# A change to a kernel

A Trainium2 kernel in raw Bass for eight cores. Each change is traced through the code before it is run; then its result is given, and at the end why.

## The inputs

From the reference program:

~~~python
kernel_name = 'mk_adj_preln_d1_adj_r2_325dd4'
~~~

The reference program's inputs, by name, type and shape, before any split over the cores:

~~~text
x: float32 [128, 120, 512]
adj: float32 [120, 120]
L0_gnn_W1: float32 [512, 128]
L0_gnn_b1: float32 [128]
L0_gnn_W2: float32 [128, 512]
L0_gnn_b2: float32 [512]
L0_gnn_g_w: float32 [128, 120]
L0_gnn_g_b: float32 [128]
L0_gnn_th_w: float32 [128, 120]
L0_gnn_th_b: float32 [128]
L0_gnn_ph_w: float32 [128, 120]
L0_gnn_ph_b: float32 [128]
L0_gnn_wo_w: float32 [120, 128]
L0_gnn_wo_b: float32 [120]
L0_gnn_bn_gamma: float32 [120]
L0_gnn_bn_beta: float32 [120]
L0_gnn_bn_mean: float32 [120]
L0_gnn_bn_var: float32 [120]
~~~

## The kernel

This version passes the check below. Parts that the changes do not touch are left out, as marked.

~~~python
import itertools
from contextlib import ExitStack
import numpy as np
import concourse.bass as bass
from concourse import mybir
from concourse.alu_op_type import AluOpType as ALU
F32, F32R = mybir.dt.float32, mybir.dt.float32r
ACT = mybir.ActivationFunctionType
AX = mybir.AxisListType.X
# ... lines 10 to 15 stand in the diff
STEPS = N - 2
FACTORS = 7
LEAF = 15
LEAF_AT = LEAF + 1
SWEEP_AT = LEAF_AT + 24
SLOTS = 12
SCHEDULE = (("D Lk", "X2", "S", "rS A1", "", "dp Lmax", "", "c", "cL", "e2", "t3 rE", "dlt"),
            ("", "", "", "", "den", "", "", "rden", "ns", "o", "nf o2", "thr rc2"))
LATE = ("D", "Lk", "X2")
LATE_FROM = 76
SWEEPS = 48
TRIED_FIRST, TRIED, TRIED_LAST = 10, 16, 8
TRIED_MOST = max(TRIED_FIRST, TRIED, TRIED_LAST)
REFINE, LEAF_REFINE = (1, 3), 2
RUN = 15
RUNS = N // RUN
EPS = 2.0 ** -24
LN_EPS = 1e-5
BN_EPS = 1e-5
def shape_constants():
    p = np.arange(P)[:, None]
    n = np.arange(N)[None, :]
    parts = {
        "ident": p == np.arange(P)[None, :],
        "ones": np.ones((P, P)),
# ... lines 41 to 54 left out
class Chain:
    def __init__(self, engine, sem):
        self.engine, self.sem, self.n = engine, sem, 0
# ... lines 58 to 60 left out
    def wait(self, back=0):
        if self.n > back:
            self.engine.wait_ge(self.sem, self.n - back)
    def link(self, ins):
        self.mark(ins)
        self.wait()
# ... lines 67 to 70 left out
def gnn_block(nc, x, adj, W1, b1, W2, b2, g_w, g_b, th_w, th_b, ph_w, ph_b, wo_w, wo_b,
              bn_gamma, bn_beta, bn_mean, bn_var, consts, out):
    _, at = shape_constants()
    with ExitStack() as ctx:
# ... lines 75 to 78 left out
        def sem(name):
            return ctx.enter_context(nc.semaphore(name))
        bank = [ctx.enter_context(nc.psum_tensor(f"bank{i}", [P, 512], F32)) for i in range(8)]
# ... lines 82 to 84 left out
        ident, ones, above = (const(k) for k in ("ident", "ones", "above"))
        last, index, row_no, frac, spread, tiny = (
            const(k) for k in ("last", "index", "row", "frac", "spread", "tiny"))
        w1_sb = sb("w1_sb", P, DC, HID)
        w2_sb = sb("w2_sb", P, D)
        b2_row = sb("b2_row", 1, D)
        b2_all = sb("b2_all", P, D)
        b1_col = sb("b1_col", P, 1)
        gwb = sb("gwb", P, N1)
        thb = sb("thb", P, N1)
        phb = sb("phb", P, N1)
        wo_sb = sb("wo_sb", P, HID)
        bn = sb("bn", P, 8)
        bnw = sb("bnw", P, 8)
        woS = sb("woS", P, HID)
# ... lines 100 to 102 left out
        id1 = sb("id1", P, N1)
# ... lines 104 to 109 left out
        F = sb("F", P, 3 * (STEPS + 2) + 1)
# ... lines 111 to 167 left out
        PP = sb("PP", P, RUN + 1, 2 * RUNS)
        rP = sb("rP", P, RUN + 1, 2 * RUNS)
# ... lines 170 to 183 left out
        Y = sb("Y", P, BATCH * HID)
        yb = sb("yb", P, 2, HID)
# ... lines 186 to 194 left out
        w2H = sbr("w2H", P, D)
        w2L = sbr("w2L", P, D)
        fw = sb("fw", P, 3, HID)
        fwH = sbr("fwH", P, 3, HID)
        fwL = sbr("fwL", P, 3, HID)
# ... lines 200 to 216 left out
        s_setv = sem("setup_on_dve")
        s_ls = sem("leaf_sign_ready")
        s_bn = sem("batch_norm_ready")
# ... lines 220 to 232 left out
        s_colp = sem("column_half_updated")
        s_col = sem("column_updated")
        s_pg = sem("p_ready")
        s_qg = sem("q_ready")
        s_row = sem("update_rows")
        s_xrow = sem("update_x_rows")
        s_rx = sem("x_rows_copied")
        s_Aq = sem("matrix_half_updated")
        s_A = sem("matrix_updated")
        s_end = sem("first_entry")
        s_T = sem("tridiagonal_row_ready_and_spread")
        s_V = sem("reflectors_ready")
        s_G = sem("reflector_dots")
        s_L = sem("reflector_factor_ready")
        s_pw = sem("power_product")
        s_pc = sem("power_copied")
        s_Q = sem("transform_ready")
        s_lw = sem("leaf_square_ready")
        s_ln = sem("leaf_normalised_and_squared")
        s_lr = sem("leaf_root_ready")
        s_leaf = sem("leaf_step")
        s_lm = sem("leaf_entry_before_last_ready")
        s_ld = sem("leaf_entries_multiplied")
        s_dp = sem("leaf_mean_ready")
# ... lines 257 to 262 stand in the diff
        s_lp = sem("sweeps_joined_on_dve")
        s_lq = sem("sweeps_joined_on_pe")
        s_tb = sem("leaf_results_turned_and_spread")
        s_lam = sem("largest_eigenvalue_spread")
        s_ind = sem("shifts_compared")
        s_cs = sem("shifts_counted")
        s_xl = [sem("x_loaded_0"), sem("x_loaded_1")]
        s_ysum = sem("row_sum_ready")
        s_ymean = sem("row_mean_ready")
        s_yrelu = sem("relu_ready")
        s_ysq = sem("square_sum_ready")
        s_yrstd = sem("rstd_ready")
        s_ytr = sem("relu_transposed")
        s_yev = sem("relu_transpose_copied")
        s_ymm = sem("first_product")
        s_pool = sem("pool_step")
        s_act = sem("act_step")
        s_fold = sem("folded_weights_ready")
        s_fp = sem("weights_turned_and_copied")
        s_ur = sem("vectors_turned_and_multiplied")
        s_hmm = sem("h_product")
        s_h = sem("h_ready")
        s_yb = sem("first_product_fetched")
        s_omm = sem("out_product")
# ... lines 287 to 321 left out
        def _(sp):
            sp.dma_start(A0[0:N, :], adj).then_inc(s_adj, 16)
            sp.dma_start(C[:, :], consts).then_inc(s_adj, 16)
            for i, v in enumerate((bn_gamma, bn_beta, bn_mean, bn_var, wo_b)):
                sp.dma_start(bn[0:N, i:i + 1], column(v, N)).then_inc(s_w, 16)
            sp.dma_start(b1_col[:, :], column(b1, HID)).then_inc(s_w, 16)
            for t, w, b in ((gwb, g_w, g_b), (thb, th_w, th_b), (phb, ph_w, ph_b)):
                sp.dma_start(t[:, 0:N], w).then_inc(s_w, 16)
                sp.dma_start(t[:, N:N1], column(b, HID)).then_inc(s_w, 16)
            sp.dma_start(wo_sb[0:N, :], wo_w).then_inc(s_w, 16)
            sp.dma_start(w1_sb[:, :, :], W1.rearrange("(c p) h -> p c h", p=P)).then_inc(s_w, 16)
            sp.dma_start(w2_sb[:, :], W2).then_inc(s_w, 16)
            sp.dma_start(b2_row[:, :], b2.rearrange("(o d) -> o d", o=1)).then_inc(s_w, 16)
# ... lines 335 to 343 left out
            for b in range(2, BATCH):
# ... lines 345 to 354 left out
            for b in range(2, BATCH):
                store(b - 2, b % 2)
                load_res(b, b % 2, True)
            for par in range(2):
                store(BATCH - 2 + par, par)
            for par in range(2):
                sp.wait_ge(s_st[par], 16 * (BATCH // 2))
        @block.vector
        def _(dve):
# ... lines 364 to 382 left out
            ch.mark(dve.tensor_copy(unit, ident[0:N, 0:N - 1][:, ::-1]))
            ch.mark(dve.tensor_reduce(col[0:N, 0:1], A, AX, ALU.add))
            ch.link(TT(L1[0:N, :], A, ident[0:N, 0:N], ALU.mult))
            ch.link(dve.tensor_reduce(col[0:N, 1:2], L1[0:N, :], AX, ALU.add))
            ch.link(TT(col[0:N, 2:3], col[0:N, 0:1], col[0:N, 1:2], ALU.subtract))
# ... lines 388 to 390 left out
            TS(L2[0:N, :], ident[0:N, 0:N], col[0:N, 7:8], None, ALU.mult).then_inc(s_setv, 1)
            ch.link(STT(out=L1[0:N, :], in0=ident[0:N, 0:N], scalar=col[0:N, 3:4], in1=A,
# ... lines 393 to 398 left out
            ch.link(TT(LQ[0:N, 0:N], bank[1][0:N, 0:N], LQ[0:N, 0:N], ALU.add))
            A1 = LQ[0:N, 0:N]
            ch.link(STT(out=A1, in0=A1, scalar=0.5, in1=ident[0:N, 0:N], op0=ALU.mult, op1=ALU.subtract))
# ... lines 402 to 604 left out
                ch.mark(STT(out=Q, in0=Q, scalar=-1e25, in1=pick, op0=ALU.max, op1=ALU.mult))
                yield
                ch.mark(STT(out=B, in0=B, scalar=-1e25, in1=pick, op0=ALU.max, op1=ALU.mult))
                yield
                ch.wait(back=1)
                ch.mark(dve.tensor_reduce(dn, Q, AX, ALU.add))
                yield
                ch.wait(back=1)
                ch.mark(dve.tensor_reduce(up, B, AX, ALU.add))
                yield
                ch.mark(TS(al, a, lam, None, ALU.subtract))
                yield
                ch.wait(back=1)
                ch.mark(dve.reciprocal(ev[:, 4, 0:n - 1], dn[:, 0:n - 1]))
                yield
                ch.mark(dve.reciprocal(ev[:, 3, 1:n], up[:, 1:n]))
                yield
            def runs_begin():
                ch.mark(dve.tensor_copy(NE[:, 0, :], nE2[:, 0:N]))
                ch.mark(dve.tensor_copy(NE[:, 1, 1:N], nE2[:, 1:N][:, ::-1]))
                ch.mark(dve.memset(NE[:, 1, 0:1], 0.0))
                ch.mark(dve.memset(ZZ[:, 0:2, :, :], 0.0))
                ch.mark(dve.memset(RR[:, :, 0:1], 1.0))
# ... lines 628 to 634 stand in the diff
                    return t.rearrange("p g (b i) -> p (g b) i", i=RUN)[:, :, i].unsqueeze(2).broadcast_to([P, 2 * RUNS, 2])
                ch.mark(TT(zs_[:, 0, :, :], ZZ[:, 0, :, :], at_(NE, 0), ALU.mult))
                for i in range(RUN):
                    if i == 0:
                        ch.wait(back=1)
                    else:
                        ch.wait()
                    ch.mark(TT(zt[:, :, :], ZZ[:, i + 1, :, :], at_(DD, i), ALU.mult))
                    if i + 1 < RUN:
                        ch.mark(TT(zs_[:, (i + 1) % 2, :, :], ZZ[:, i + 1, :, :], at_(NE, i + 1), ALU.mult))
                    ch.wait(back=1 if i + 1 < RUN else 0)
                    ch.mark(TT(ZZ[:, i + 2, :, :], zt[:, :, :], zs_[:, i % 2, :, :], ALU.add))
                ch.wait()
                ends = ZZ[:, RUN:RUN + 2, :, :].rearrange("p i (g b) v -> p i g b v", g=2)
                ch.mark(dve.reciprocal(rr[:, :], ends[:, 0, :, 0, 0]))
                ch.wait()
                ch.mark(STT(out=RR[:, :, 1], in0=rr[:, :], scalar=1e30, in1=ends[:, 1, :, 0, 0], op0=ALU.min, op1=ALU.mult))
                ch.wait()
                for b in range(1, RUNS - 1):
                    ch.mark(TT(ry[:, 0, :, :], ends[:, :, :, b, 0], RR[:, :, b].unsqueeze(1).broadcast_to([P, 2, 2]), ALU.mult))
                    ch.wait()
                    ch.mark(TT(ry[:, 1, :, :], ry[:, 0, :, :], ends[:, :, :, b, 1], ALU.add))
                    ch.wait()
                    ch.mark(dve.reciprocal(rr[:, :], ry[:, 1, 0, :]))
                    ch.wait()
                    ch.mark(STT(out=RR[:, :, b + 1], in0=rr[:, :], scalar=1e30, in1=ry[:, 1, 1, :], op0=ALU.min, op1=ALU.mult))
                    ch.wait()
# ... lines 662 to 668 stand in the diff
                def run_view(v):
                    return v.rearrange("p (b i) -> p b i", i=RUN)
                up, dn, ru, rd = (ev[:, i, 0:N] for i in range(1, 5))
                for g, q, r in ((0, dn, rd), (1, up[:, ::-1], ru[:, ::-1])):
                    ch.mark(STT(out=run_view(q), in0=side(rP, g, 0), scalar=1e25, in1=side(PP, g, 1), op0=ALU.min, op1=ALU.mult))
                    ch.mark(STT(out=run_view(r), in0=side(rP, g, 1), scalar=1e25, in1=side(PP, g, 0), op0=ALU.min, op1=ALU.mult))
            def twisted(ch, n, e, an, refine, al, ends_too):
                _, up, dn, ru, rd, z = (ev[:, i, 0:n] for i in range(6))
                ch.wait()
                gam, oh2 = ev[:, 6, 0:n], ev[:, 7, 0:n]
                cum = ev[:, 6, 1:n + 1]
                gs, yt, yb, Pd, Pu = (XB[:, i, 0:n] for i in range(5))
                FD, FU = XB[:, 5, 1:n + 1], XB[:, 6, 0:n]
                if ends_too:
                    ch.mark(dve.reciprocal(rd[:, n - 1:n], dn[:, n - 1:n]))
                    yield
                    ch.mark(dve.reciprocal(ru[:, 0:1], up[:, 0:1]))
                    yield
                ch.mark(TT(gam, dn, up, ALU.add))
                yield
                ch.wait()
                ch.mark(TT(gs, gam, al, ALU.subtract))
                yield
# ... lines 692 to 896 left out
            def begin_part(k, i):
                if (k, i) >= held[0] and next(begin, None) == "turn":
                    turns.append(k if i < 2 else k + 1)
                    held[0] = turns[-1], SLOTS - 3
# ... lines 901 to 969 left out
                did("S", dve.tensor_reduce(S, L0, AX, ALU.add))
            lc = Chain(dve, s_leaf)
            begin, held = leaf_begin(), [(LEAF_AT, SLOTS // 2)]
# ... lines 973 to 1051 left out
            ch.link(TT(TR[0:1, 1:1 + STEPS], TR[0:1, 1:1 + STEPS], xy[0:1, :], ALU.mult))
# ... lines 1053 to 1056 left out
            TT(V[0:N, :], ident[0:N, 1:N - 1][:, ::-1], V[0:N, :], ALU.subtract).then_inc(s_V, 1)
            dve.wait_ge(s_T, 2)
            ch.link(dve.tensor_copy(T[:, :], bank[3][:, 0:2 * N + 1]))
            VV = bank[2][0:STEPS, 0:STEPS]
            dve.wait_ge(s_G, 1)
            ch.link(TT(VL[0:STEPS, :], VV, ident[0:STEPS, 0:STEPS], ALU.mult))
            ch.link(dve.tensor_reduce(dg[0:STEPS, 0:1], VL[0:STEPS, :], AX, ALU.add))
            ch.link(dve.reciprocal(dg[0:STEPS, 1:2], dg[0:STEPS, 0:1]))
            ch.link(TS(dg[0:STEPS, 2:3], dg[0:STEPS, 1:2], -2.0, None, ALU.mult))
# ... lines 1066 to 1082 left out
            def leaf_signs():
# ... lines 1084 to 1298 left out
                lc.wait()
                lc.mark(TS(fac, fac, -1.0, None, ALU.add))
                yield
                lc.wait()
                lc.mark(TS(fac, fac, nz, 1.0, ALU.mult, ALU.add))
                yield
                lc.wait()
                dve.tensor_tensor(lf[:, 500:501], sgnS, fac, ALU.mult).then_inc(s_ls, 1)
                yield
            beside = itertools.chain(late_sweeps(), leaf_signs())
            for _ in bisect(ch, 2, N, a, e, an, bank[2][:, 0:1]):
                next(beside, None)
            for _ in beside:
                pass
            runs_begin()
            is_low, is_high, centre, quarter, reach_, step_, middle, move, below_ = (bi[:, i:i + 1] for i in range(14, 23))
            ch.mark(TT(is_high, is_high, is_low, ALU.subtract))
            ch.mark(TS(quarter, w, 0.25, None, ALU.mult))
            ch.mark(STT(out=centre, in0=w, scalar=0.5, in1=lo, op0=ALU.mult, op1=ALU.add))
            ch.wait(back=2)
            ch.mark(TS(is_low, is_high, 0.5, None, ALU.mult))
            ch.wait()
            ch.mark(STT(out=lam, in0=is_low, scalar=w, in1=centre, op0=ALU.mult, op1=ALU.add))
            ch.mark(TT(is_high, is_high, is_high, ALU.mult))
# ... lines 1323 to 1329 stand in the diff
            ch.wait()
            ch.mark(TS(negative, ev[:, 2, 0:N], 0.0, None, ALU.is_lt))
            ch.mark(TT(reach_, reach_, reach_, ALU.mult))
            ch.wait(back=1)
            ch.link(dve.tensor_reduce(below_, negative, AX, ALU.add))
            ch.link(TS(below_, below_, row_no, None, ALU.is_le))
            ch.link(TS(below_, below_, -2.0, 1.0, ALU.mult, ALU.add))
            ch.mark(STT(out=middle, in0=below_, scalar=step_, in1=centre, op0=ALU.mult, op1=ALU.add))
            for _ in twisted(ch, N, e, an, REFINE[0], DD[:, 0, :], False):
                pass
            ch.link(TT(move, lam, middle, ALU.subtract))
# ... lines 1341 to 1347 stand in the diff
            dve.wait_ge(s_setv, 5)
            dve.wait_ge(s_ls, 2)
            in_half = {}
            def done(name, ins):
                ch.mark(ins)
                in_half[name] = ch.n
            def need(*names):
                dve.wait_ge(s_v, max(in_half[name] for name in names))
            ch.wait()
            done("gaps", TS(dAB, dAB, lam, None, ALU.subtract))
            done("masses", dve.tensor_reduce(sgn[:, 0:8], al.rearrange("p (c i) -> p c i", i=LEAF), AX, ALU.add))
            done("ends_A", TT(zAB[:, 0, :], ec[:, 0:7, LEAF - 1], zc[:, 0:7, LEAF - 2], ALU.mult))
            need("gaps")
            done("rgaps", dve.reciprocal(dAB, dAB))
            done("ends_B", TT(zAB[:, 1, :], eN[:, 1:8, 0], zc[:, 1:8, 1], ALU.mult))
            need("masses")
            done("mass", dve.tensor_tensor_scan(sgn[:, 8:16], sgn[:, 0:8], sgn[:, 0:8], 0.0, ALU.add, ALU.bypass))
            done("turned", TT(cz, cz, zc[:, 1:8, 0], ALU.mult))
            need("rgaps", "ends_B")
            done("ends", TT(zAB, zAB, dAB, ALU.mult))
            need("mass")
            done("inA", TS(ia[:, 0, :], sgn[:, 8:15], half, None, ALU.is_gt))
            need("turned")
# ... lines 1371 to 1419 left out
            TS(dgs[0:N, :], ident[0:N, 0:N], t0[0:N], None, ALU.mult).then_inc(s_setv, 1)
            dve.wait_ge(s_ur, 4)
            STT(out=uiT[0:N, :], in0=bank[2][0:N, 0:N], scalar=t0[0:N], in1=ident[0:N, 0:N], op0=ALU.mult,
# ... lines 1423 to 1426 left out
            ch.mark(dve.tensor_copy(fw[0:N1, 2, 0:N], bank[5][0:N1, 0:N]))
            ch.mark(dve.tensor_copy(woU[:, :], bank[5][:, 128:128 + N]))
            ch.wait(back=1)
            ch.mark(upper(fwH[0:N1, 2, 0:N], fw[0:N1, 2, 0:N]))
            ch.wait()
            lower(fwL[0:N1, 2, 0:N], fw[0:N1, 2, 0:N], fwH[0:N1, 2, 0:N]).then_inc(s_fold, 1)
            def keep_out(b, par):
# ... lines 1434 to 1436 left out
                TT(outA[0:N, :], bank[1][0:N, :], b2_all[0:N, :], ALU.add).then_inc(s_o, 1)
# ... lines 1438 to 1440 left out
                upper(outH[0:N1, par, :], outA[0:N1, :]).then_inc(s_oh, 1)
# ... lines 1442 to 1444 left out
            def lower_psi_g(b, par):
                dve.wait_ge(s_ps, b + 1)
                lower(psiL[0:N1, par, :], bank[2][0:N1, 0:HALF], psiH[0:N1, par, :]).then_inc(s_psl, 1)
# ... lines 1448 to 1497 left out
            for b in range(1, BATCH - 1):
                turn(b, b % 2)
            turn(BATCH - 1, 1, more=False)
            sums(BATCH - 1, 1)
            lower_probs(BATCH - 1, 1)
            residual(BATCH - 1, 1)
        @block.scalar
        def _(act):
            RX = bank[6], bank[1]
            def p_term(k):
# ... lines 1508 to 1511 left out
                act.activation(RPS[0:n, k % 2, 0:n], bank[0][0:n, 0:n], ACT.Copy,
                               scale=F[0:n, 3 * k + 3:3 * k + 4]).then_inc(s_rx, 1)
            def x_term(k):
# ... lines 1515 to 1517 left out
                act.activation(RXS[0:n, k % 2, 0:n], RX[k % 2][0:n, 0:n], ACT.Copy,
                               scale=qg[0:n, k:k + 1]).then_inc(s_rx, 1)
# ... lines 1520 to 1522 left out
            def leaf_normal(s):
                act.wait_ge(s_leaf, rS_done[s])
                act.activation(lf[:, 48:48 + LEAF], REC[:, s + 1, 16:16 + LEAF], ACT.Copy, scale=rS).then_inc(s_ln, 1)
                act.wait_ge(s_dp, s + 1)
                act.activation(lf[:, 96:96 + LEAF], REC[:, s, 0:LEAF], ACT.Square, scale=-1.0,
                               bias=dp).then_inc(s_ln, 1)
            def leaf_sign(s):
                act.wait_ge(s_leaf, t3_done[s])
                act.activation(sd, t3, ACT.Sign, bias=tiny[0:1])
            def leaf_root(s):
                act.wait_ge(s_lw, s + 1)
                act.activation(root, dlt, ACT.Sqrt, scale=dlt, bias=e2).then_inc(s_lr, 1)
            def leaf_entries(s):
                act.wait_ge(s_lb, 2 * s + 1)
                act.activation(d_m, dlt, ACT.Identity, scale=2.0, bias=d_l).then_inc(s_lm, 1)
                act.wait_ge(s_lm, s + 1)
                act.activation(dd, d_m, ACT.Abs, scale=d_l).then_inc(s_ld, 1)
            for k in range(STEPS):
                act.wait_ge(s_dx, k + 1)
                act.activation(sq[0:N - 1 - k, k:k + 1], bank[3][0:N - 1 - k, 3:4], ACT.Sqrt,
                               scale=4.0).then_inc(s_sq, 1)
# ... lines 1544 to 1560 left out
            act.activation(VT[0:STEPS, :], bank[6][0:STEPS, 0:N][:, ::-1], ACT.Copy)
            act.activation(WT[0:STEPS, :], bank[6][0:STEPS, 0:N], ACT.Copy).then_inc(s_pc, 1)
            act.wait_ge(s_pw, 2)
            act.activation(PT[0:STEPS, 0, :], bank[2][0:STEPS, 128:128 + STEPS], ACT.Copy).then_inc(s_pc, 1)
            for j in range(FACTORS):
                act.wait_ge(s_pw, j + 3)
                if j < FACTORS - 1:
                    act.activation(WT[0:STEPS, :], bank[6][0:STEPS, 0:N], ACT.Copy)
                    act.activation(PW[0:STEPS, 1 - j % 2, :], bank[2][0:STEPS, 0:STEPS], ACT.Copy)
                    act.activation(PT[0:STEPS, 1 - j % 2, :], bank[2][0:STEPS, 128:128 + STEPS],
                                   ACT.Copy).then_inc(s_pc, 1)
                else:
                    act.activation(WT[0:STEPS, :], bank[6][0:STEPS, 0:N][:, ::-1], ACT.Copy,
                                   scale=dg[0:STEPS, 2:3]).then_inc(s_pc, 1)
            act.wait_ge(s_pw, FACTORS + 3)
            act.activation(QT[0:N, :], bank[5][0:N, 0:N], ACT.Copy).then_inc(s_Q, 1)
# ... lines 1577 to 1581 left out
            def row_sum(b, par):
# ... lines 1583 to 1585 left out
                act.activation(scr[0:N, :], xin[0:N, par, :], ACT.Copy,
                               accum_out=st[0:N, par, 0:1]).then_inc(s_ysum, 1)
            def relu_squares(b, par):
# ... lines 1589 to 1591 left out
                act.activation(rl[0:N, par, :], xin[0:N, par, :], ACT.Relu,
                               bias=st[0:N, par, 1:2]).then_inc(s_yrelu, 1)
                act.wait_ge(s_ysum, b + 1)
                if b >= 2:
                    act.wait_ge(s_pool, b + POOL0 - 1)
                act.activation(scr[0:N, :], xin[0:N, par, :], ACT.Square, bias=st[0:N, par, 1:2],
                               accum_out=st[0:N, par, 2:3]).then_inc(s_ysq, 1)
            def keep_relu_t(b, par):
                act.wait_ge(s_ytr, b + 1)
                if b >= 2:
                    act.wait_ge(s_ymm, b - 1)
                act.activation(rlT[:, par, :, :], bank[7][:, 0:DC * N].rearrange("p (c n) -> p c n", c=DC),
                               ACT.Copy).then_inc(s_yev, 1)
            def keep_first(b, par):
                act.wait_ge(s_ymm, b + 1)
                act.wait_ge(s_yrstd, b + 1)
                act.activation(Y[0:N, b * HID:(b + 1) * HID], bank[1][0:N, 0:HID], ACT.Copy,
                               scale=st[0:N, par, 5:6]).then_inc(s_act, 1)
            def ln_turn(k, par):
                if 0 <= k < BATCH:
                    keep_first(k, par)
                if k + 3 < BATCH:
                    row_sum(k + 3, 1 - par)
                if -2 <= k < BATCH - 2:
# ... lines 1616 to 1633 stand in the diff
            act.activation(Yt[0:N, :], bank[1][0:N, 0:N], ACT.Copy).then_inc(s_ur, 1)
            act.wait_ge(s_ur, 3)
            act.activation(UR[0:N, :], bank[2][0:N, 0:N], ACT.Copy).then_inc(s_ur, 1)
            def stage1(b, par):
                act.wait_ge(s_hmm, b + 1)
                if b >= 2:
                    act.wait_ge(s_omm, b - 1)
                act.activation(hTH[:, par, :], bank[1][:, 0:N], ACT.Relu, bias=b1_col[:, :])
                act.activation(hT[:, par, :], bank[1][:, 0:N], ACT.Relu, bias=b1_col[:, :]).then_inc(s_h, 1)
            def stage1b(b, par):
                act.wait_ge(s_psmm, b + 1)
                if b >= 2:
                    act.wait_ge(s_fmm, b - 1)
                act.activation(psiH[0:N1, par, :], bank[2][0:N1, 0:HALF], ACT.Copy).then_inc(s_ps, 1)
                act.wait_ge(s_gtmm, b + 1)
                if b >= 2:
                    act.wait_ge(s_fin, b - 1)
                act.activation(gTH[:, par, :, :], bank[3][:, 0:2 * N].rearrange("p (m n) -> p m n", m=2),
                               ACT.Copy).then_inc(s_gt, 1)
            def softmax(b, par):
                if b >= 1:
                    act.wait_ge(s_pn, 2 * b)
                    act.wait_ge(s_rs, b)
                for c in range(DC):
                    if c % 2 == 0:
                        act.wait_ge(s_mx, 2 * b + c // 2 + 1)
                    act.activation(pr[:, c, :], bank[4 + c // 2][:, HALF * (c % 2):HALF * (c % 2 + 1)],
                                   ACT.Exp, bias=nmax[:, par, c:c + 1],
                                   accum_out=ssum[:, par, c:c + 1]).then_inc(s_exp, 1)
            def stage2(b, par):
                if b >= 1:
                    act.wait_ge(s_fin, b)
                for m in range(2):
                    act.wait_ge(s_ptmm, 2 * b + m + 1)
                    act.activation(prH[:, m, :], bank[6 + m][:, :], ACT.Copy).then_inc(s_pt, 1)
# ... lines 1669 to 1677 left out
            for b in range(1, BATCH - 1):
                turn(b, b % 2)
            turn(BATCH - 1, 1, more=False)
            stage2(BATCH - 1, 1)
        @block.gpsimd
        def _(pool):
# ... lines 1684 to 1720 left out
                    pool.wait_ge(s_dp, s + 1)
                    pool.wait_ge(s_lb, 2 * s)
                    pool.tensor_tensor(d_l, dp, base, ALU.add).then_inc(s_lb, 1)
                elif s < SWEEPS:
                    pool.wait_ge(s_ns, s + 1)
                    pool.wait_ge(s_lb, 2 * s + 1)
                    pool.tensor_tensor(base, base, ns, ALU.subtract).then_inc(s_lb, 1)
            x_factor(0)
            for k in range(STEPS):
                c = slice(k, k + 1)
                m = N - 1 - k
                if k >= 1:
                    update(k - 1)
                pool.wait_ge(s_sb, k + 1)
                pool.wait_ge(s_rv, k + 1)
                pool.tensor_tensor(gam[0:m, c], SB[0:m, c], rv[0:m, c], ALU.mult).then_inc(s_gr, 1)
                pool.wait_ge(s_gr, 2 * k + 1)
                pool.tensor_tensor(gr[0:m, c], gam[0:m, c], rv[0:m, c], ALU.mult).then_inc(s_gr, 1)
                if k >= SWEEP_AT:
                    leaf_entry(k - SWEEP_AT)
            update(STEPS - 1)
            for half_sweep in range(STEPS - SWEEP_AT, 2 * SWEEPS):
                leaf_entry(half_sweep)
# ... lines 1744 to 1749 stand in the diff
                    pool.wait_ge(s_ysq, b - 1)
                pool.tensor_tensor(st[0:N, par, 1:2], st[0:N, par, 0:1], bi[0:N, 9:10],
                                   ALU.mult).then_inc(s_ymean, 1)
# ... lines 1753 to 1767 stand in the diff
            pool.wait_ge(s_bn, 1)
# ... lines 1769 to 1778 stand in the diff
                    pool.wait_ge(s_ptmm, 2 * b)
                for c in range(0, DC, DC // 2):
                    half_ = slice(c, c + DC // 2)
                    pool.tensor_tensor(prn[:, half_, :], pr[:, half_, :],
                                       rsum[:, par, half_].unsqueeze(2).broadcast_to([P, DC // 2, HALF]),
                                       ALU.mult).then_inc(s_pn, 1)
            def fetch(b, par):
                pool.wait_ge(s_act, b + 1)
                if b >= 2:
                    pool.wait_ge(s_hmm, b - 1)
                pool.tensor_copy(yb[0:N, par, :], Y[0:N, b * HID:(b + 1) * HID]).then_inc(s_yb, 1)
            def lower_out(b, par):
                pool.wait_ge(s_oh, b + 1)
                pool.tensor_tensor(outL[0:N1, par, :], outA[0:N1, :], outH[0:N1, par, :].bitcast(F32),
                                   ALU.subtract).then_inc(s_ol, 1)
            fetch(0, 0)
            fetch(1, 1)
            lower_out(0, 0)
            fetch(2, 0)
            lower_out(1, 1)
            normalise(0, 0)
            for b in range(2, BATCH - 2):
                fetch(b + 1, (b + 1) % 2)
                lower_out(b, b % 2)
                normalise(b - 1, (b - 1) % 2)
            fetch(BATCH - 1, 1)
            for b in (BATCH - 2, BATCH - 1):
                lower_out(b, b % 2)
                normalise(b - 1, (b - 1) % 2)
            normalise(BATCH - 1, 1)
        @block.tensor
        def _(pe):
# ... lines 1811 to 1813 left out
            mm(bank[0][0:N, 0:1], A0[0:N, :], ones[0:N, 0:1], start=True, stop=True).then_inc(s_setp, 1)
            pe.wait_ge(s_setv, 2)
            mm(bank[0][0:N, 0:N], ones[0:N, 0:N], L2[0:N, :], start=True, stop=True).then_inc(s_setp, 1)
            pe.wait_ge(s_setv, 3)
            pe.transpose(bank[1][0:N, 0:N], LQ[0:N, 0:N], ident[0:N, 0:N]).then_inc(s_setp, 1)
# ... lines 1819 to 1821 left out
            def count_shifts(call, n, to):
                pe.wait_ge(s_ind, call)
                mm(to[0:n], CC[0:N, 0:n], ones[0:N, 0:1], start=True, stop=True).then_inc(s_cs, 1)
            def spread_leaf():
                pe.wait_ge(s_lt, 2)
                mm(turned[:, 16:16 + 2 * LEAF + 1], ones[0:1, :], LR[0:1, :], start=True, stop=True).then_inc(s_lt, 1)
            def turn_leaf():
                pe.wait_ge(s_setv, 4)
                for i in range(3):
                    l_ = pe.transpose(turned[0:1, 64 + 16 * i:64 + 16 * i + LEAF], lv[0:LEAF, i:i + 1],
                                      ident[0:LEAF, 0:LEAF])
                l_.then_inc(s_tb, 1)
            def rows(k):
# ... lines 1835 to 1838 left out
                mm(bank[0][0:n, 0:n], spread(F[0:n, 3 * k + 4:3 * k + 5], n), ident[0:n, 0:n], start=True,
                   stop=True).then_inc(s_row, 1)
            def x_rows(k):
# ... lines 1842 to 1844 left out
                mm(RX[k % 2][0:n, 0:n], spread(F[0:n, 3 * k + 3:3 * k + 4], n), ident[0:n, 0:n], start=True,
                   stop=True).then_inc(s_xrow, 1)
            for k in range(STEPS):
# ... lines 1848 to 1860 left out
                if k == LEAF_AT - 1:
                    mm(turned[0:1, 0:1], LQ[0:N, N - 1:N], ident[0:N, N - 1:N], start=True, stop=True).then_inc(s_lt, 1)
# ... lines 1863 to 1870 left out
                mm(bank[5][0:m, k:k + 1], spread(cols[0:m, k:k + 1] if k >= 1 else LQ[0:m, m - 1:m], m), ident[0:m, m - 1:m], start=True,
# ... lines 1872 to 1874 left out
            mm(bank[3][0:1, 16:17], LQ[0:N, N - 1:N], ident[0:N, N - 1:N], start=True, stop=True).then_inc(s_end, 1)
            pe.wait_ge(s_T, 1)
            mm(bank[3][:, 0:2 * N + 1], ones[0:1, :], TR[0:1, :], start=True, stop=True).then_inc(s_T, 1)
            pe.wait_ge(s_V, 1)
            pe.transpose(bank[6][0:STEPS, 0:N], V[0:N, :], ident[0:N, 0:N]).then_inc(s_pw, 1)
            mm(bank[2][0:STEPS, 0:STEPS], V[0:N, :], V[0:N, :], start=True, stop=True).then_inc(s_G, 1)
            def reflectors():
                pe.wait_ge(s_L, 1)
                pe.transpose(bank[2][0:STEPS, 128:128 + STEPS], PW[0:STEPS, 0, :],
                             ident[0:STEPS, 0:STEPS]).then_inc(s_pw, 1)
# ... lines 1885 to 1893 left out
                mm(bank[5][0:N, 0:N], ident[0:N, 0:N], ident[0:N, 0:N], start=True, stop=False)
                mm(bank[5][0:N, 0:N], VT[0:STEPS, :], WT[0:STEPS, :], start=False, stop=True).then_inc(s_pw, 1)
            def transposes(b, par):
# ... lines 1897 to 1899 left out
                for c in range(DC):
                    last_ = pe.transpose(bank[7][:, c * N:(c + 1) * N], rl[0:N, par, c * P:(c + 1) * P],
                                         ident[0:N, 0:N])
                last_.then_inc(s_ytr, 1)
            def first_begin(b, par):
                pe.wait_ge(s_yev, b + 1)
                if b >= 1:
                    pe.wait_ge(s_act, b)
                for c in range(DC // 2):
                    mm(bank[1][0:N, 0:HID], rlT[:, par, c, :], w1_sb[:, c, :], start=c == 0, stop=False,
                       skip_group_check=True)
            def first_end(b, par):
                for c in range(DC // 2, DC):
                    last_ = mm(bank[1][0:N, 0:HID], rlT[:, par, c, :], w1_sb[:, c, :], start=False,
                               stop=c == DC - 1, skip_group_check=True)
                last_.then_inc(s_ymm, 1)
            def turn_sweeps():
                pe.wait_ge(s_Q, 1)
                pe.wait_ge(s_rec, 16)
                for i in range(2):
                    pe.transpose(bank[5][0:LEAF, 64 * i:64 * i + SWEEPS], RS[0:SWEEPS, 16 * i:16 * i + LEAF],
                                 ident[0:SWEEPS, 0:SWEEPS])
                pe.wait_ge(s_lp, 1)
                mm(bank[6][0:LEAF, 0:3 * (SWEEPS + 1)], ones[0:1, 0:LEAF],
                   RW[0:1, 1:4, :].rearrange("o g s -> o (g s)"), start=True, stop=True).then_inc(s_lq, 1)
            def join_sweeps():
                for g in range(4):
                    pe.wait_ge(s_lp, g + 2)
                    mm(bank[5][0:LEAF, 128:129], ones[0:LEAF, 0:LEAF],
                       PK[0:LEAF, 5, (g + 1) * SWEEPS // 4:(g + 1) * SWEEPS // 4 + 1], start=True, stop=True).then_inc(s_lq, 1)
                pe.wait_ge(s_lp, 6)
                mm(bank[3][0:1, 0:SWEEPS], ones[0:LEAF, 0:1], PK[0:LEAF, 3, 0:SWEEPS], start=True, stop=True)
                for i, v in enumerate((0, 1, 3)):
                    l_ = pe.transpose(bank[3][0:1, 64 + 16 * i:64 + 16 * i + LEAF], PC[0:LEAF, v:v + 1],
                                      ident[0:LEAF, 0:LEAF])
                l_.then_inc(s_lq, 1)
# ... lines 1936 to 1941 stand in the diff
            transposes(0, 0)
            transposes(1, 1)
            join_sweeps()
            pe.wait_ge(s_w1, 1)
# ... lines 1946 to 1951 stand in the diff
                    first_begin(k + 1, (k + 1) % 2)
# ... lines 1953 to 1965 stand in the diff
            pe.wait_ge(s_ur, 2)
            mm(bank[2][0:N, 0:N], Yt[0:N, :], QT[0:N, :], start=True, stop=True).then_inc(s_ur, 1)
            pe.wait_ge(s_setv, 6)
            pe.wait_ge(s_ur, 4)
            mm(bank[1][0:N, 0:N], UR[0:N, :], dgs[0:N, :], start=True, stop=True).then_inc(s_setp, 1)
            pe.wait_ge(s_setv, 7)
            pe.wait_ge(s_fold, 1)
            mm(bank[5][0:N1, 0:N], id1[0:N, :], uiT[0:N, :], start=True, stop=True)
            mm(bank[5][:, 128:128 + N], woS[0:N, :], uiT[0:N, :], start=True, stop=True).then_inc(s_setp, 1)
            pe.wait_ge(s_setv, 8)
            def parts(to, a, b, start=True, stop=True):
                for i, (p, q) in enumerate(((0, 0), (1, 0), (0, 1))):
                    l_ = mm(to, a[p], b[q], start=start and i == 0, stop=stop and i == 2)
                return l_
            def h_of(b, par):
                if b >= 1:
                    pe.wait_ge(s_o, b)
                pe.wait_ge(s_yb, b + 1)
                mm(bank[1][:, 0:N], yb[0:N, par, :], U[0:N, :], start=True, stop=True).then_inc(s_hmm, 1)
            def out_of(b, par):
                pe.wait_ge(s_hl, b + 1)
                parts(bank[1][0:N, :], (hTH[:, par, :], hTL[:, par, :]), (w2H[:, :], w2L[:, :])).then_inc(s_omm, 1)
            def phi_g(b, par):
                pe.wait_ge(s_oh, b + 1)
                if b == 0:
                    pe.wait_ge(s_fold, 2)
# ... lines 1992 to 1994 left out
                oh_, ol_ = outH[0:N1, par, :], outL[0:N1, par, :]
                wh = [fwH[0:N1, i, :] for i in range(2)]
                wl = [fwL[0:N1, i, :] for i in range(2)]
# ... lines 1998 to 2004 left out
            def psi_gt(b, par):
                pe.wait_ge(s_ph, b + 1)
                mm(bank[2][0:N1, 0:HALF], thb[:, :], phP[:, par, :], start=True, stop=True).then_inc(s_psmm, 1)
# ... lines 2008 to 2012 left out
            def scores(b, par):
# ... lines 2014 to 2016 left out
                for c in range(DC):
                    cs_ = slice(c * P, (c + 1) * P)
                    l_ = parts(bank[4 + c // 2][:, HALF * (c % 2):HALF * (c % 2 + 1)],
                               (outH[0:N1, par, cs_], outL[0:N1, par, cs_]),
                               (psiH[0:N1, par, :], psiL[0:N1, par, :]))
                l_.then_inc(s_fmm, 1)
            def turn_probs(b, par):
                if b >= 1:
                    pe.wait_ge(s_ptl, 2 * b)
                for h in range(2):
                    pe.wait_ge(s_pn, 2 * b + h + 1)
                    for m in range(2):
                        for c in range(h * DC // 2, (h + 1) * DC // 2):
                            l_ = pe.transpose(bank[6 + m][:, c * P:(c + 1) * P],
                                              prn[:, c, m * P:(m + 1) * P], ident[:, :])
                        if h == 1:
                            l_.then_inc(s_ptmm, 1)
            def final_a(b, par):
                if b >= 1:
                    pe.wait_ge(s_res, b)
                parts(bank[0][0:N, :], (fwH[0:N1, 2, 0:N], fwL[0:N1, 2, 0:N]),
                      (outH[0:N1, par, :], outL[0:N1, par, :]), stop=False).then_inc(s_fa, 1)
# ... lines 2039 to 2062 left out
            for b in range(1, BATCH - 1):
                turn(b, b % 2)
            turn(BATCH - 1, 1, more=False)
            final_a(BATCH - 1, 1)
            turn_probs(BATCH - 1, 1)
            final_b(BATCH - 1, 1)
# ... lines 2069 to 2071 left out
def kernel(**inputs):
# ... lines 2073 to 2078 left out
    for name in _INS:
# ... lines 2080 to 2082 left out
        shape = (BATCH, N, D) if name == "x" else a.shape
# ... lines 2084 to 2087 left out
    args.append(nc.dram_tensor("out_0_dram", (BATCH, N, D), _mybir.dt.float32, kind="ExternalOutput").ap())
    gnn_block(nc, *args)
    x_all = arrays["in_x_dram"]
    in_maps = [{**arrays, "in_x_dram": _np.ascontiguousarray(x_all[c * BATCH:(c + 1) * BATCH])} for c in range(CORES)]
    r = _run(nc, in_maps, core_ids=list(range(CORES)))
    return _np.concatenate([r.results[c]["out_0_dram"] for c in range(CORES)], axis=0)
~~~

## The check

Each version is built for the chip and then run in the instruction-level simulator with its race detector on. The run must end, and the outputs must be finite and agree with the reference within bounds. A version can fail by a data race, a semaphore race, a deadlock, NaN or inf, wrong values, a read of memory that it has not written, or a refusal by the build. The simulator fills memory that was never written with NaN and refuses most reads of bytes that still belong to an earlier tile. The race detector takes semaphore waits and drains, with what follows from them, as order. Queue order serves between TensorE's matmuls and transposes, except in the row-tile case below; on another engine it does not order a compute instruction's write after an earlier compute instruction's read, whatever the distance. It also counts as data races, when nothing orders them, two engines on one PSUM bank and 32-partition quadrant, reads included; two matmuls from different row tiles of one tiling mode into one bank and quadrant; and two Pool instructions in which different Q7 cores both read or both write the same 16 partitions, the cores being counted from each operand's start partition. A wait on an engine's compute instruction covers its earlier compute instructions. Most reads of SBUF or PSUM bytes last written under another tensor's name are refused, padding included.

## Change 1, to the kernel above

~~~diff
--- before.py
+++ after.py
@@ -10,6 +10,7 @@
 P = 128
 N, D, HID, CORES = 120, 512, 128, 8
 BATCH = 128 // CORES
+HELD = BATCH - 3
 N1 = N + 1
 DC = D // P
 HALF = D // 2
@@ -257,6 +258,7 @@
         s_ns = sem("leaf_shift_ready")
         s_lb = sem("leaf_entry_ready")
         s_begin = sem("leaf_begin_step")
+        s_near = sem("last_factorisation_done")
         s_lt = sem("leaf_row_ready_and_spread")
         s_rd = sem("sweeps_done")
         s_rec = sem("sweeps_turned")
@@ -628,7 +630,7 @@
                 ch.wait()
                 ch.mark(dve.memset(ZZ[:, 1, :, 0:1], 1.0))
                 ch.mark(dve.memset(ZZ[:, 0, :, 1:2].rearrange("p (g b) v -> p g b v", g=2)[:, :, 1:RUNS, :], 1.0))
-            def factors(a):
+            def factors(a, held):
                 ch.mark(TS(DD[:, 0, :], a, lam, None, ALU.subtract))
                 ch.mark(TS(DD[:, 1, :], a[:, ::-1], lam, None, ALU.subtract))
                 def at_(t, i):
@@ -662,7 +664,12 @@
                 by_run = RR[:, :, :].rearrange("p g b -> p (g b)").unsqueeze(1).broadcast_to([P, RUN + 1, 2 * RUNS])
                 ch.link(TT(PP[:, :, :], ZZ[:, 1:RUN + 2, :, 0], by_run, ALU.mult))
                 ch.link(STT(out=PP[:, :, :], in0=PP[:, :, :], scalar=0.0, in1=ZZ[:, 1:RUN + 2, :, 1], op0=ALU.add, op1=ALU.add))
-                ch.link(TS(rP[:, :, :], PP[:, :, :], 1e-37, None, ALU.add))
+                guarded = TS(rP[:, :, :], PP[:, :, :], 1e-37, None, ALU.add)
+                if held:
+                    ch.link(guarded)
+                else:
+                    guarded.then_inc(s_near, 1)
+                    dve.wait_ge(s_near, 1)
                 ch.link(dve.reciprocal(rP[:, :, :], rP[:, :, :]))
                 def side(t, g, lo_):
                     return t[:, lo_:lo_ + RUN, g * RUNS:(g + 1) * RUNS].rearrange("p i b -> p b i")
@@ -1323,7 +1330,7 @@
             ch.wait()
             ch.mark(STT(out=reach_, in0=is_high, scalar=1.0, in1=quarter, op0=ALU.add, op1=ALU.mult))
             ch.mark(STT(out=step_, in0=is_high, scalar=-1.0, in1=quarter, op0=ALU.add, op1=ALU.mult))
-            factors(a)
+            factors(a, True)
             dve.wait_ge(s_tb, 2)
             dve.tensor_copy(sgn[0:N, 120:121], bank[3][0:N, 0:1]).then_inc(s_ls, 1)
             negative = rP.rearrange("p i b -> p (i b)")[:, 0:N]
@@ -1341,7 +1348,7 @@
             ch.link(TT(below_, move, move, ALU.mult))
             ch.link(STT(out=move, in0=below_, scalar=reach_, in1=move, op0=ALU.is_le, op1=ALU.mult))
             ch.link(TT(lam, move, middle, ALU.add))
-            factors(a)
+            factors(a, False)
             for _ in twisted(ch, N, e, an, REFINE[1], DD[:, 0, :], False):
                 pass
             TS(half, t0, 0.5, None, ALU.mult).then_inc(s_setv, 1)
@@ -1616,18 +1623,22 @@
                     keep_relu_t(k + 2, par)
                 if k + 3 < BATCH:
                     relu_squares(k + 3, 1 - par)
+            def fold():
+                act.wait_ge(s_fp, 1)
+                act.activation(fw[0:N1, 0:2, :], bank[3][0:N1, 0:2 * HID].rearrange("p (g h) -> p g h", g=2), ACT.Copy)
+                act.activation(fwH[0:N1, 0:2, :], bank[3][0:N1, 0:2 * HID].rearrange("p (g h) -> p g h", g=2), ACT.Copy)
+                act.activation(b2_all[:, :], bank[4][:, :], ACT.Copy)
+                act.activation(w2H[:, :], w2_sb[:, :], ACT.Copy)
+                act.wait_ge(s_bn, 4)
+                act.activation(woS[0:N, :], wo_sb[0:N, :], ACT.Copy, scale=bnw[0:N, 1:2])
+                act.activation(id1[0:N, 0:N], ident[0:N, 0:N], ACT.Copy)
+                act.activation(id1[0:N, N:N1], bnw[0:N, 3:4], ACT.Identity, scale=bnw[0:N, 1:2],
+                               bias=bn[0:N, 1:2]).then_inc(s_fp, 1)
             for k in range(-3, BATCH):
+                if k + 3 == HELD:
+                    fold()
+                    act.wait_ge(s_near, 1)
                 ln_turn(k, k % 2)
-            act.wait_ge(s_fp, 1)
-            act.activation(fw[0:N1, 0:2, :], bank[3][0:N1, 0:2 * HID].rearrange("p (g h) -> p g h", g=2), ACT.Copy)
-            act.activation(fwH[0:N1, 0:2, :], bank[3][0:N1, 0:2 * HID].rearrange("p (g h) -> p g h", g=2), ACT.Copy)
-            act.activation(b2_all[:, :], bank[4][:, :], ACT.Copy)
-            act.activation(w2H[:, :], w2_sb[:, :], ACT.Copy)
-            act.wait_ge(s_bn, 4)
-            act.activation(woS[0:N, :], wo_sb[0:N, :], ACT.Copy, scale=bnw[0:N, 1:2])
-            act.activation(id1[0:N, 0:N], ident[0:N, 0:N], ACT.Copy)
-            act.activation(id1[0:N, N:N1], bnw[0:N, 3:4], ACT.Identity, scale=bnw[0:N, 1:2],
-                           bias=bn[0:N, 1:2]).then_inc(s_fp, 1)
             act.wait_ge(s_setv, 5)
             act.activation(bi[:, 7:8], bi[:, 3:4], ACT.Sqrt).then_inc(s_setup, 1)
             act.wait_ge(s_ur, 1)
@@ -1744,6 +1755,11 @@
             pool.wait_ge(s_w, 16 * WEIGHTS)
             pool.tensor_scalar(w1_sb[:, :, :], w1_sb[:, :, :], float(D) ** 0.5, 1.0, ALU.mult,
                                ALU.mult).then_inc(s_w1, 1)
+            def fold():
+                pool.wait_ge(s_fp, 2)
+                pool.tensor_tensor(w2L[:, :], w2_sb[:, :], w2H[:, :].bitcast(F32), ALU.subtract)
+                pool.tensor_tensor(fwL[0:N1, 0:2, :], fw[0:N1, 0:2, :], fwH[0:N1, 0:2, :].bitcast(F32),
+                                   ALU.subtract).then_inc(s_fold, 1)
             def ln(b, par):
                 pool.wait_ge(s_ysum, b + 1)
                 if b >= 2:
@@ -1753,15 +1769,13 @@
                 pool.wait_ge(s_ysq, b + 1)
                 pool.tensor_tensor(st[0:N, par, 3:4], st[0:N, par, 2:3], bi[0:N, 10:11],
                                    ALU.add).then_inc(s_pool, 1)
+                if b == HELD - 1:
+                    fold()
                 pool.wait_ge(s_pool, b + POOL0 + 1)
                 if b >= 2:
                     pool.wait_ge(s_act, b - 1)
                 pool.tensor_tensor(st[0:N, par, 5:6], st[0:N, par, 3:4], bi[0:N, 8:9],
                                    ALU.pow).then_inc(s_yrstd, 1)
-            ln(0, 0)
-            ln(1, 1)
-            for b in range(2, BATCH):
-                ln(b, b % 2)
             gamma, mean, var, bias = (bn[0:N, i:i + 1] for i in (0, 2, 3, 4))
             pool.tensor_tensor(bnw[0:N, 0:1], var, bi[0:N, 13:14], ALU.add).then_inc(s_bn, 1)
             pool.tensor_tensor(bnw[0:N, 3:4], bias, mean, ALU.subtract).then_inc(s_bn, 1)
@@ -1769,10 +1783,10 @@
             pool.tensor_tensor(bnw[0:N, 2:3], bnw[0:N, 0:1], bi[0:N, 8:9], ALU.pow).then_inc(s_bn, 1)
             pool.wait_ge(s_bn, 3)
             pool.tensor_tensor(bnw[0:N, 1:2], bnw[0:N, 2:3], gamma, ALU.mult).then_inc(s_bn, 1)
-            pool.wait_ge(s_fp, 2)
-            pool.tensor_tensor(w2L[:, :], w2_sb[:, :], w2H[:, :].bitcast(F32), ALU.subtract)
-            pool.tensor_tensor(fwL[0:N1, 0:2, :], fw[0:N1, 0:2, :], fwH[0:N1, 0:2, :].bitcast(F32),
-                               ALU.subtract).then_inc(s_fold, 1)
+            ln(0, 0)
+            ln(1, 1)
+            for b in range(2, BATCH):
+                ln(b, b % 2)
             def normalise(b, par):
                 pool.wait_ge(s_rs, b + 1)
                 if b >= 1:
@@ -1936,6 +1950,11 @@
             def spread_sign():
                 pe.wait_ge(s_ls, 1)
                 mm(bank[3][0:N, 0:1], ones[0:1, 0:N], lf[0:1, 500:501], start=True, stop=True).then_inc(s_tb, 1)
+            def fold_begin():
+                pe.wait_ge(s_ls, 2)
+                pe.transpose(bank[3][0:N1, 0:HID], gwb[:, :], ident[:, :])
+                pe.transpose(bank[3][0:N1, HID:2 * HID], phb[:, :], ident[:, :])
+                mm(bank[4][:, :], ones[0:1, :], b2_row[0:1, :], start=True, stop=True).then_inc(s_fp, 1)
             reflectors()
             count_shifts(2, N, bank[2][:, 0:1])
             turn_sweeps()
@@ -1946,6 +1965,8 @@
             first_begin(0, 0)
             first_end(0, 0)
             for k in range(BATCH):
+                if k == HELD - 3:
+                    fold_begin()
                 if k + 2 < BATCH:
                     transposes(k + 2, k % 2)
                 if k + 1 < BATCH:
@@ -1953,13 +1974,9 @@
                     first_end(k + 1, (k + 1) % 2)
                 if k == 4:
                     spread_sign()
-            pe.wait_ge(s_ls, 2)
-            pe.wait_ge(s_act, BATCH)
-            pe.transpose(bank[3][0:N1, 0:HID], gwb[:, :], ident[:, :])
-            pe.transpose(bank[3][0:N1, HID:2 * HID], phb[:, :], ident[:, :])
-            mm(bank[4][:, :], ones[0:1, :], b2_row[0:1, :], start=True, stop=True).then_inc(s_fp, 1)
             pe.wait_ge(s_fp, 2)
             z, lam = ev[0:N, 5, 0:N], bi[0:N, 5:6]
+            pe.wait_ge(s_act, BATCH)
             pe.wait_ge(s_setv, 5)
             pe.transpose(bank[1][0:N, 0:N], z, ident[0:N, 0:N]).then_inc(s_ur, 1)
             mm(bank[7][:, 0:1], last[0:N, :], lam, start=True, stop=True).then_inc(s_lam, 1)
~~~

### Trace

1. Hunks in order.
   - `HELD = BATCH - 3`: BATCH = 128 // 8 = 16, so HELD = 13.
   - New semaphore `s_near`.
   - `factors(a, held)` gains a parameter. The TS that writes `rP` now either goes through `ch.link` or increments `s_near`, which DVE then waits on.
   - First call `factors(a, True)`; second call `factors(a, False)`.
   - ACT: the block of seven activations moves into `fold()`, run before `ln_turn` at k + 3 == 13, followed by a wait on `s_near`. It touches banks 3 and 4, `fw`, `fwH`, `b2_all`, `w2H`, `woS`, `id1`, `s_fp`, `s_bn`.
   - Pool: `w2L` and `fwL` move into `fold()` inside `ln(12)`; the four `bnw` instructions move before `ln(0)`.
   - PE: `fold_begin` (banks 3, 4) moves to k == 10; the wait `s_act >= BATCH` moves below `s_fp >= 2`.

2. DVE chain. In the second call the TS is not marked in `ch`, so does the in-place reciprocal still see it complete? `guarded.then_inc(s_near, 1)` then `dve.wait_ge(s_near, 1)` orders it. The reciprocal itself is `ch.link`, whose wait uses `ch.n` after its own mark. No `back=` wait spans the unmarked instruction. Later waits take `ch.n` or `in_half[name] = ch.n`, both computed while building, so the smaller count shifts them together. The TS carries one increment. Only `rP` is written and nothing unordered touches it. Closed for the printed consumers.

3. `s_near` counts. The first call takes `held=True` and gives no increment; the second gives one. Two waiters, both for 1, one increment: no ambiguity. The parameter `held` shadows the DVE list `held` only inside `factors`, which does not use the list.

4. Trip alignment. ACT: k = -3 gives 0, not 13. k = 9 gives 12, not 13. k = 10 gives 13, so `fold()` runs after `ln_turn(9)`. PE: k = 10 equals HELD - 3, before `transposes(12)`. Pool: b == 12.

5. Can PE reach `fold_begin`? It must finish k = 9: `transposes(11)`, `first_begin(10)` with `s_yev >= 11` and `s_act >= 10`, and `first_end(10)`. `keep_relu_t(10)` is in `ln_turn(8)` and gives `s_yev` = 11. `keep_first(9)` opens `ln_turn(9)` and gives `s_act` = 10; it needs `s_ymm >= 10`, from `first_end(9)` at PE trip 8. The relu of item 11 came in `ln_turn(8)`. All of this lies before ACT's `fold()`. `ln_turn(9)` also needs `s_ytr >= 12` for `keep_relu_t(11)`, from PE trip 9, before `fold_begin`. No cycle.

6. `fold_begin` waits `s_ls >= 2`. The second increment is the DVE copy of `bank[3][0:N, 0:1]`, behind `s_tb >= 2`. `spread_sign` gives that at k == 4, before k = 10. Closed.

7. Pool in `ln(12)`. It waits `s_fp >= 2` after `s_ysq >= 13`. Does ACT need anything from Pool that now sits behind this wait? ACT before `fold()` ends with `relu_squares(12)`, which needs the mean of item 12 (issued earlier in `ln(12)`) and `s_pool >= 12 + POOL0 - 1`, reached by `ln(10)`. `keep_first(9)` needs `s_yrstd >= 10`. The rstd of item 12 is wanted only by `keep_first(12)`, after `fold()`. Inside `fold()` ACT waits `s_bn >= 4`: with the old Pool order this would have been a cycle, since those increments stood after every `ln`. They now stand before `ln(0)`. Closed by that move.

8. ACT then waits `s_near`. DVE needs `s_tb` = 2 (PE trip 4) and the first refinement. The printed path from there to the second `factors` has no wait on ACT, Pool or PE beyond it. Parts of `twisted` are left out; its printed lines wait only on its chain. After `s_near`, `ln_turn(10)` gives `s_act` = 11, which `first_begin(11)` wants. Last trips: `ln(13)` waits `s_ysum >= 14` from `row_sum(13)` in `ln_turn(10)`; `ln(15)` takes its sum from `ln_turn(12)`. These progress once `s_near` is 1.

9. Early `bnw` work. The inputs `bn` come by DMA, covered by `pool.wait_ge(s_w, 16 * WEIGHTS)` just above. `bi[0:N, 13:14]` has its writer in lines left out. Could its order have come from a wait inside `ln`? The Pool loop before has waited on `s_gr`, `s_rv` and `s_sb` for every reflector, which covers early setup by Pool and by the engines feeding those waits. The exact write is not printed, a small residue. The internal waits for `s_bn` are kept, and all the operands start at partition 0, so cores match.

10. PSUM banks. With the `s_act >= 16` wait gone before `fold_begin`, is any ACT access to bank 3 or 4 open? LN on ACT uses bank 1 (`keep_first`) and bank 7 (`keep_relu_t`). Earlier ACT reads of bank 3 lie before the `s_act` and `s_yev` values PE has already waited for. DVE's last printed read of bank 3 is behind `s_ls` = 2. The old `fold_begin` could likewise meet any DVE instruction after that point until one depending on later PE work. The bank 1 accumulation is closed by `first_end(10)`, and other banks are not in its zero region, which the Trainium skill's PSUM page limits to the written bank. ACT's reads follow `s_fp` = 1, and PE passes `s_fp >= 2` before any later work on these banks.

11. Banks 1 and 7 after the loop: `pe.wait_ge(s_act, BATCH)` still stands before `pe.transpose(bank[1]...)` and the `bank[7][:, 0:1]` product. `s_act` = 16 covers all `keep_relu_t`, being earlier on ACT.

12. Operands. `gwb`, `phb` and `b2_row` are loaded: PE waited `s_w1 >= 1`, which Pool gives after `s_w`. ACT's `w2_sb` read follows through `s_fp`, and `wo_sb` through `s_bn`. The destinations `fw`, `fwH`, `woS`, `id1`, `b2_all`, `w2H` are not touched by the remaining LN trips. Pool reads only SBUF and follows `s_fp` = 2.

13. `s_fold`: Pool's increment comes first. DVE's follows the `bank[5]` products, which PE issues only after `s_fold >= 1`. So 1 can only be Pool's, and `s_fp` values 1 and 2 are chained. No semaphore race.

14. Weighing. The arithmetic is unchanged and only order moves. The riskiest new access is PE writing banks 3 and 4 during the LN loop, closed by `pe.wait_ge(s_ls, 2)`. The riskiest wait is ACT's `s_bn >= 4`, closed by the `bnw` block preceding `ln(0)`. Left-out waits in `twisted` and the writer of `bi` column 13 are the residue. The forecast is a pass.

Verdict before the run: it passes the check (chance of passing: 90 in 100).

### Result

The version passed the check.

## Why change 1 passed

A near version failed with a data race:

~~~text
PsumBankConflict: PSUM bank conflict (core 0): PE WRITE(bank1) and the earlier Activation READ(bank1) both use PSUM bank 1, partitions 0-31, and nothing orders them: the earlier instruction is Activation instruction #752 and engine PE is only synchronized with Activation instructions through #751.
Prior Instruction I-11396 : ACT Activation wait:S[rstd_ready]>=16 out=[dt.float32@Y_set+1920:[[2048, 120], [1, 128]]] in=[dt.float32@bank1_set:[[512, 120], [1, 128]], 0, dt.float32@st_set+13:[[16, 120], [1, 1]], 0] func=ActivationFunctionType.Copy  update:S[act_step]++1
[cut]
~~~

From that version to this one:

~~~diff
--- before.py
+++ after.py
@@ -1977,4 +1977,5 @@
             pe.wait_ge(s_fp, 2)
             z, lam = ev[0:N, 5, 0:N], bi[0:N, 5:6]
+            pe.wait_ge(s_act, BATCH)
             pe.wait_ge(s_setv, 5)
             pe.transpose(bank[1][0:N, 0:N], z, ident[0:N, 0:N]).then_inc(s_ur, 1)
~~~

The easiest place to break is the end of the LN loop on bank 1. `keep_first(15)` reads `bank[1]` on ACT, and PE then writes `bank[1]` with the transpose of `z`. Formerly `pe.wait_ge(s_fp, 2)` came after every `ln_turn`, and `s_act` had been waited for before the fold. With `fold()` now before `ln_turn(10)`, `s_fp` = 2 says nothing about `keep_first(10)` to `keep_first(15)`. The loop's own last wait, `pe.wait_ge(s_act, b)` in `first_begin(15)`, reaches 15. `s_setv` comes from DVE, whose printed path up to its fifth increment takes nothing from `keep_first(15)`. Only `pe.wait_ge(s_act, BATCH)`, BATCH = 16, orders the pair.

The near version lacks that one line. Its message names Activation #752, waiting `S[rstd_ready]>=16` and reading `bank1_set`, which is `keep_first(15)`. PE is synchronized only through #751, which fits `keep_first(14)` and `s_act` = 15.

The rule comes from the PSUM page and the check: two engines on one bank and quadrant need an order.

Banks 3 and 4 are kept by `s_ls` = 2 and the `s_fp` exchange. ACT's `s_bn >= 4` is kept from deadlock by the `bnw` block ahead of `ln(0)`.

The trace in hindsight. The forecast was right. Step 11 holds the deciding line: `pe.wait_ge(s_act, BATCH)` before the bank 1 transpose. Step 14 ranked banks 3 and 4 as the riskiest access, while the near version broke on bank 1. Step 8 leaned on the unprinted part of `twisted`, step 9 on the unprinted writer of `bi` column 13, and step 7 on the unprinted POOL0. The pass settles these for the simulator; no chip run is shown.

To carry over. When work whose completion semaphore used to follow a loop moves into that loop, recheck what each later wait on it still covers. The last trip's PSUM reader must be covered, by a wait for its own full count or by other order that follows from waits and drains, before another engine reuses that bank and quadrant.
